# A change to a kernel

A Trainium2 kernel in raw Bass. Each change is traced through the code before it is run; then its result is given, and at the end why.

## The inputs

The reference program's inputs, by name, type and shape:

~~~text
x: float32 [64, 256, 256]
ctx_1024: float32 [64, 77, 256]
mask_BxSxS2_ik0: int32 [64, 256, 77]
g_xattn: float32 [1]
g_ffn: float32 [1]
L0_xattn_W: float32 [256, 256]
L0_xattn_b: float32 [256]
L0_ffn_weight: float32 [256, 256]
~~~

## The kernel

This version passes the check below. Lines that stand in the diff are not repeated here, as marked.

~~~python
from contextlib import ExitStack
import concourse.bass as bass
from concourse import mybir
F32 = mybir.dt.float32
F32R = mybir.dt.float32r
I32 = mybir.dt.int32
ALU = mybir.AluOpType
ACT = mybir.ActivationFunctionType
AX = mybir.AxisListType
P = 128
B = 32
N = 8
R = 4
AHEAD = 5
EPS = 1e-5
ROOT = 16.0
NEG = -1e9
DMA = 16
def flamingo_block(nc: bass.Bass, x: bass.AP, ctx: bass.AP, mask: bass.AP, g_xattn: bass.AP,
                   g_ffn: bass.AP, w_q: bass.AP, b_q: bass.AP, w_ffn: bass.AP, out: bass.AP):
    NB, S, D = x.shape
    K = ctx.shape[1]
    T = S // P
    C = D // P
    assert ROOT * ROOT == D and T == 2 and C == 2 and K <= P and NB % N == 0 and 2 * C * K <= 512 and T * D <= 512
    x_rows = x.rearrange("b (p j) d -> b p j d", j=T)
    out_rows = out.rearrange("b (p j) d -> b p j d", j=T)
    mask_pairs = mask.rearrange("b (p j) k -> p b j k", j=T)
    ctx_keys = ctx.rearrange("b k d -> k b d")
    G = P // B
    H = -(-2 * K // B)
    ctx_cols = ctx.rearrange("b k (i e) -> i (b k) e", i=G)
    wq_rows = w_q.rearrange("(p c) i -> p c i", c=C)
    with ExitStack() as stack:
        def sb(name, shape, dt=F32):
            return stack.enter_context(nc.sbuf_tensor(name, shape, dt))
        def ps(name, shape):
            return stack.enter_context(nc.psum_tensor(name, shape, F32))
        def sem(name):
            return stack.enter_context(nc.semaphore(name))
        ident = sb("ident", [P, P])
        wq_raw = sb("wq_raw", [P, C, D])
        wq_c = sb("wq_c", [P, C, D])
        wf_raw = sb("wf_raw", [P, C, D])
        wf_neg = sb("wf_neg", [P, C, D])
        wf_sign = sb("wf_sign", [P, C, D])
        wf_c = sb("wf_c", [P, C, D])
        wf_t = sb("wf_t", [P, C, D], F32R)
        row_sum = sb("row_sum", [P, 2 * C])
        row_mean = sb("row_mean", [P, 2 * C])
# ... lines 51 to 56 stand in the diff
        eps = sb("eps", [P, T])
        one = sb("one", [P, T])
        x_in = sb("x_in", [P, N, T, D])
        mask_in = sb("mask_in", [P, N, T, K], I32)
        ctx_v = sb("ctx_v", [K, N, D])
        ctx_sq = sb("ctx_sq", [P, 2, H, B, C])
        ctx_t = sb("ctx_t", [P, 2, C, H * B])
        m_sb = sb("m_sb", [P, C, R, K])
        xs = sb("xs", [P, 2, T, D])
        x_t = sb("x_t", [P, 2, C, S])
        neg_mask = sb("neg_mask", [P, 2, T, K])
        neg_l = sb("neg_l", [P, 2, T, K])
        neg_max = sb("neg_max", [P, R, T])
        prob = sb("prob", [P, 2, T, K])
        prob_sum = sb("prob_sum", [P, R, T])
        recip = sb("recip", [P, R, T])
        c1 = sb("c1", [P, R, T])
        p_t = sb("p_t", [K, 2, S])
        x1 = sb("x1", [P, R, T, D])
        x1_hi = sb("x1_hi", [P, 2, C, S], F32R)
        x1_lo = sb("x1_lo", [P, 2, C, S], F32R)
        st1 = sb("st1", [P, R, T, 3])
        ve1 = sb("ve1", [P, R, T])
        rstd1 = sb("rstd1", [P, R, T])
        mr1 = sb("mr1", [P, R, T])
        shift1 = sb("shift1", [P, R, T])
        st2 = sb("st2", [P, R, T, 3])
        ve2 = sb("ve2", [P, R, T])
        rstd2 = sb("rstd2", [P, R, T])
        c2 = sb("c2", [P, R, T])
        ffn_scaled = sb("ffn_scaled", [P, 2, D])
        y = sb("y", [P, R, T, D])
        xt_ps = ps("xt_ps", [P, C, S])
        ctx_ps = ps("ctx_ps", [P, 512])
        l_ps = ps("l_ps", [P, 512])
        pt_ps = ps("pt_ps", [P, 512])
        pv_ps = ps("pv_ps", [P, T, D])
        x1t_ps = ps("x1t_ps", [P, C, S])
        ffn_ps = [ps(f"ffn_ps{j}", [P, 512]) for j in range(T)]
        wq_loaded = sem("wq_loaded")
        bq_loaded = sem("bq_loaded")
        gates_loaded = sem("gates_loaded")
        wf_loaded = sem("wf_loaded")
        ident_ready = sem("ident_ready")
        half_ready = sem("half_ready")
# ... lines 102 to 107 stand in the diff
        wft_ready = sem("wft_ready")
        x_loaded = [sem(f"x_loaded{r}") for r in range(N)]
        mask_loaded = [sem(f"mask_loaded{h}") for h in range(N // 2)]
        ctx_loaded = [sem(f"ctx_loaded{h}") for h in range(N // 2)]
        y_stored = [sem(f"y_stored{r}") for r in range(R)]
        stats1_done = sem("stats1_done")
        ve1_done = sem("ve1_done")
        rstd1_done = sem("rstd1_done")
        mr1_done = sem("mr1_done")
        shift1_done = sem("shift1_done")
        xs_done = sem("xs_done")
# ... lines 119 to 124 stand in the diff
        pt_psum = sem("pt_psum")
        pt_done = sem("pt_done")
        recip_done = sem("recip_done")
        c1_done = sem("c1_done")
        pv_psum = sem("pv_psum")
        x1_done = sem("x1_done")
        stats2_done = sem("stats2_done")
        ve2_done = sem("ve2_done")
        rstd2_done = sem("rstd2_done")
        c2_done = sem("c2_done")
        x1t_psum = sem("x1t_psum")
        hi_done = sem("hi_done")
        lo_done = sem("lo_done")
        ffn_psum = sem("ffn_psum")
        ffn_scaled_done = sem("ffn_scaled_done")
        y_done = sem("y_done")
        y_last_done = sem("y_last_done")
        sq_loaded = [sem(f"sq_loaded{h}") for h in range(2)]
        keys_psum = sem("keys_psum")
        keys_done = sem("keys_done")
        m_psum = sem("m_psum")
        m_done = sem("m_done")
        def at_least(eng, s, value):
            if not isinstance(value, int) or value > 0:
                eng.wait_ge(s, value)
        def landed(t0, n, ring=N):
            return t0 * (DMA // ring) + DMA * (n // ring + 1)
        def squares(t0, n):
            return not isinstance(t0, int) or 4 <= t0 + n < NB - 2
        def sq_landed(t0, n):
            return t0 * (G * DMA // 4) + G * DMA * (n // 4)
        def exists(t0, n):
            return not isinstance(t0, int) or 0 <= t0 + n < NB
# ... lines 158 to 168 stand in the diff
            for t in range(LAST, END):
                slot(t - t % N, t % N)
        block = stack.enter_context(nc.Block())
        @block.sync
        def _(sp):
            def load_x(t0, n):
                sp.dma_start(x_in[:, n % N], x_rows[t0 + n]).then_inc(x_loaded[n % N], DMA)
            def load_mask(t0, n):
                i = n % N
                sp.dma_start(mask_in[:, i:i + 2],
                             mask_pairs[:, bass.ds(t0 + n, 2)]).then_inc(mask_loaded[i // 2], DMA)
            def load_ctx(t0, n):
                i = n % N
                sp.dma_start(ctx_v[:, i:i + 2],
                             ctx_keys[:, bass.ds(t0 + n, 2)]).then_inc(ctx_loaded[i // 2], DMA)
            load_x(0, 0)
            load_ctx(0, 0)
            load_x(0, 1)
            load_mask(0, 0)
            load_x(0, 2)
            load_ctx(0, 2)
            load_x(0, 3)
            load_mask(0, 2)
            load_x(0, 4)
            def load_squares(t0, n):
                h = n // 2 % 2
                for i in range(G):
                    keys = ctx_cols[i][bass.ds((t0 + n) * K, H * B)].rearrange("(h s) e -> s h e", s=B)
                    sp.dma_start(ctx_sq[i * B:(i + 1) * B, h].rearrange("p h r c -> p h (r c)"),
                                 keys).then_inc(sq_loaded[h], DMA)
            def slot(t0, r):
                t = t0 + r
                if exists(t0, r + AHEAD):
                    at_least(sp, x1_done, t - 2)
                    load_x(t0, r + AHEAD)
                if r % 2 == 0 and exists(t0, r + 4):
                    at_least(sp, pv_psum, t - 2)
                    at_least(sp, negmask_done, t - 2)
                    load_ctx(t0, r + 4)
                    load_mask(t0, r + 4)
                    if squares(t0, r + 4):
                        at_least(sp, keys_done, t + 2)
                        load_squares(t0, r + 4)
                if exists(t0, r - 3):
                    i = (r - 3) % R
                    at_least(sp, y_done, t - 2)
                    at_least(sp, y_last_done, t - 2)
                    sp.dma_start(out_rows[t - 3], y[:, i]).then_inc(y_stored[i], DMA)
            pipeline(sp, slot)
            for i in range(R):
                sp.wait_ge(y_stored[i], DMA * (NB // R))
        @block.gpsimd
        def _(pool):
            pool.memset(ident[:], 0.0).then_inc(ident_ready, 1)
            pool.memset(minus_half[:], -0.5).then_inc(half_ready, 1)
            pool.memset(eps[:], D * EPS).then_inc(half_ready, 1)
            pool.memset(one[:], 1.0 / ROOT).then_inc(half_ready, 1)
            pool.wait_ge(ident_ready, 1)
            pool.affine_select(out=ident[:], in_=ident[:], compare_op=ALU.not_equal, fill=1.0, base=0,
                               pattern=[[-1, P]], channel_multiplier=1).then_inc(ident_ready, 1)
            pool.wait_ge(half_ready, 3)
            def add_eps(st, ve, i, k, stats, ve_done):
                pool.wait_ge(stats, k)
                pool.tensor_tensor(ve[:, i], st[:, i, :, 2], eps[:], ALU.add).then_inc(ve_done, 1)
            def power(ve, res, i, k, ve_done, res_done):
                pool.wait_ge(ve_done, k)
                pool.tensor_tensor(res[:, i], ve[:, i], minus_half[:], ALU.pow).then_inc(res_done, 1)
            def negmask(n):
                pool.tensor_scalar(neg_mask[:, n % 2], mask_in[:, n % N], -1.0, NEG, ALU.add,
                                   ALU.mult).then_inc(negmask_done, 1)
            def shift(i, k):
                pool.wait_ge(rstd1_done, k)
                pool.tensor_tensor(mr1[:, i], st1[:, i, :, 1], rstd1[:, i], ALU.mult).then_inc(mr1_done, 1)
                pool.wait_ge(mr1_done, k)
                pool.tensor_tensor(shift1[:, i], one[:], mr1[:, i], ALU.subtract).then_inc(shift1_done, 1)
            def norm1(n):
# ... lines 245 to 257 stand in the diff
                    add_eps(st1, ve1, (r + 3) % R, t + 4, stats1_done, ve1_done)
                    power(ve1, rstd1, (r + 3) % R, t + 4, ve1_done, rstd1_done)
                    shift((r + 3) % R, t + 4)
                if exists(t0, r - 3):
                    i = (r - 3) % R
                    pool.wait_ge(ffn_scaled_done, t - 2)
                    if exists(t0, r - 7):
                        pool.wait_ge(y_stored[i], landed(t0, r - 7, R))
                    pool.tensor_tensor(y[:, i, T - 1], ffn_scaled[:, (r - 3) % 2], x1[:, i, T - 1],
                                       ALU.add).then_inc(y_last_done, 1)
                if exists(t0, r - 2):
                    i = (r - 2) % R
                    add_eps(st2, ve2, i, t - 1, stats2_done, ve2_done)
                    power(ve2, rstd2, i, t - 1, ve2_done, rstd2_done)
                if exists(t0, r + 1):
                    pool.wait_ge(mask_loaded[(r + 1) % N // 2], landed(t0, r + 1))
                    at_least(pool, logits_done, t)
                if exists(t0, r - 2):
                    pool.wait_ge(rstd2_done, t - 1)
# ... lines 277 to 283 stand in the diff
                if j == 0:
                    act.wait_ge(shift1_done, t0 + n + 1)
                    act.wait_ge(x_loaded[n % N], landed(t0, n))
                    at_least(act, xt_psum, t0 + n - 1)
                act.activation(xs[:, n % 2, j], x_in[:, n % N, j], ACT.Identity,
                               scale=rstd1[:, n % R, j:j + 1],
                               bias=shift1[:, n % R, j:j + 1]).then_inc(xs_done, 1)
            def keys_step(pair, count):
# ... lines 292 to 309 stand in the diff
                    ins = act.activation(wf_t[:, i], ffn_ps[i][:, 0:D], ACT.Copy)
                ins.then_inc(wft_ready, 1)
            def transposed_x(t0, n):
# ... lines 313 to 333 stand in the diff
                    at_least(act, y_last_done, t - 4)
                    act.activation(ffn_scaled[:, (r - 3) % 2], ffn_ps[T - 1][:, 0:D], ACT.Copy,
                                   scale=c2[:, (r - 3) % R, T - 1:T]).then_inc(ffn_scaled_done, 1)
                if exists(t0, r + 2):
                    scale_rows(t0, r + 2, 0)
                if exists(t0, r - 2):
                    act.wait_ge(x1t_psum, t - 1)
# ... lines 341 to 355 stand in the diff
                    m_step(1, (r // 2 + 1) % 2, t + 3)
                if exists(t0, r + 1):
# ... lines 358 to 364 stand in the diff
                dve.bn_stats(st[:, k].rearrange("p j s -> p (j s)"),
                             src[:, i].rearrange("p j d -> p d j")).then_inc(done, 1)
            def stats1(n):
                dve.wait_ge(x_loaded[n], DMA)
                moments(x_in, st1, n, n, stats1_done)
            step = [0]
            def prepared(ins):
# ... lines 372 to 381 stand in the diff
                                                              None, ALU.mult)))
# ... lines 383 to 412 stand in the diff
                    dve.wait_ge(x1_done, t - 1)
                    if exists(t0, r - 6):
# ... lines 415 to 422 stand in the diff
                    dve.wait_ge(c2_done, t - 2)
                    if exists(t0, r - 7):
                        dve.wait_ge(y_stored[i], landed(t0, r - 7, R))
                    for j in range(T - 1):
                        ins = dve.scalar_tensor_tensor(out=y[:, i, j], in0=ffn_ps[j][:, 0:D],
# ... lines 428 to 476 stand in the diff
                for c in range(C):
                    for b in range(2):
                        at = (c * 2 + b) * K
                        ins = pe.transpose(ctx_ps[:, at:at + K],
# ... lines 481 to 491 stand in the diff
                for _ in range(n):
                    pe.transpose(x1t_ps[:, 0, 0:P], ident[:], ident[:])
            pe.wait_ge(ident_ready, 2)
            warm_up(16)
            pe.wait_ge(ctx_loaded[0], DMA)
            keys_step(0)
# ... lines 498 to 503 stand in the diff
                    for o in range(C):
                        ins = pe.transpose(ffn_ps[i][:, o * P:(o + 1) * P], wf_c[:, o, i * P:(i + 1) * P],
                                           ident[:])
                ins.then_inc(wft_psum, 1)
            def transpose_x(t0, n):
                pe.wait_ge(xs_done, T * (t0 + n + 1))
                at_least(pe, xt_done, t0 + n)
                for c in range(C):
                    for j in range(T):
# ... lines 513 to 535 stand in the diff
                        pe.wait_ge(m_done, t + 2)
                    at_least(pe, logits_done, t)
                if exists(t0, r - 2):
                    pe.wait_ge(x1_done, t - 1)
                    at_least(pe, lo_done, t - 2)
                for j in range(T):
                    for c in range(C):
                        last = (j, c) == (T - 1, C - 1)
                        if exists(t0, r):
                            ins = pe.matmul(l_ps[:, j * K:(j + 1) * K],
                                            x_t[:, r % 2, c, j * P:(j + 1) * P], m_sb[:, c, r % R],
                                            start=(c == 0), stop=(c == C - 1))
                            if last:
                                ins.then_inc(l_psum, 1)
                        if exists(t0, r - 2):
                            ins = pe.transpose(x1t_ps[:, c, j * P:(j + 1) * P],
# ... lines 552 to 569 stand in the diff
                    m_step(1, (r // 2 + 1) % 2, t + 3, t + 3)
                if exists(t0, r + 1):
                    transpose_x(t0, r + 1)
                if exists(t0, r - 2):
                    pe.wait_ge(lo_done, t - 1)
                    if isinstance(t, int) and t == 2:
                        pe.wait_ge(wft_ready, 1)
                    at_least(pe, y_done, t - 2)
                    at_least(pe, ffn_scaled_done, t - 2)
                    for j in range(T):
                        for n, part in enumerate((x1_hi, x1_lo)):
                            for c in range(C):
                                ins = pe.matmul(ffn_ps[j][:, 0:D], part[:, r % 2, c, j * P:(j + 1) * P],
# ... lines 583 to 589 stand in the diff
    import concourse.bacc as _bacc
    from concourse import mybir as _mybir
    from concourse.bass_utils import run_bass_kernel_spmd as _run
    nc = _bacc.Bacc("TRN2", target_bir_lowering=False, num_devices=1)
    arrays, args = {}, []
    for name in _INS:
        a = _np.ascontiguousarray(inputs[name])
        arrays[f"in_{name}_dram"] = a
        args.append(nc.dram_tensor(f"in_{name}_dram", a.shape, _mybir.dt.from_np(a.dtype), kind="ExternalInput").ap())
    out = nc.dram_tensor("out_0_dram", inputs["x"].shape, _mybir.dt.float32, kind="ExternalOutput").ap()
    flamingo_block(nc, *args, out)
    r = _run(nc, [arrays], core_ids=[0])
    return r.results[0]["out_0_dram"]
~~~

## The check

Each version is built for the chip and then run in the instruction-level simulator with its race detector on. The run must end, and the outputs must be finite and agree with the reference within bounds. A version can fail by a data race, a semaphore race, a deadlock, NaN or inf, wrong values, a read of memory that it has not written, or a refusal by the build. The simulator fills memory that was never written with NaN and refuses most reads of bytes that still belong to an earlier tile.

## Change 1, to the kernel above

~~~diff
--- before.py
+++ after.py
@@ -51,6 +51,8 @@
         bq_col = sb("bq_col", [P, C])
         g_raw = sb("g_raw", [P, 2])
         g_tanh = sb("g_tanh", [P, 2])
+        first_exp = sb("first_exp", [P, T])
+        wq_copy = sb("wq_copy", [P, D])
         gate_attn = sb("gate_attn", [P, T])
         gate_ffn = sb("gate_ffn", [P, T])
         minus_half = sb("minus_half", [P, T])
@@ -102,6 +104,7 @@
         gate_ready = sem("gate_ready")
         tanh_ready = sem("tanh_ready")
         prep_step = sem("prep_step")
+        wq_sum_done = sem("wq_sum_done")
         wq_ready = sem("wq_ready")
         wf_ready = sem("wf_ready")
         wft_psum = sem("wft_psum")
@@ -119,6 +122,7 @@
         negmask_done = sem("negmask_done")
         xt_psum = sem("xt_psum")
         xt_done = sem("xt_done")
+        xt_half_done = sem("xt_half_done")
         l_psum = sem("l_psum")
         logits_done = sem("logits_done")
         exp_done = sem("exp_done")
@@ -158,11 +162,9 @@
         FIRST = N
         LAST = NB - N
         END = NB + 3
-        def pipeline(eng, slot, after={}):
-            for t in range(FIRST):
+        def pipeline(eng, slot, begin=0):
+            for t in range(begin, FIRST):
                 slot(t - t % N, t % N)
-                if t in after:
-                    after[t]()
             with eng.Fori(FIRST // N, LAST // N) as group:
                 for r in range(N):
                     slot(group * N, r)
@@ -245,13 +247,22 @@
                 add_eps(st1, ve1, n, n + 1, stats1_done, ve1_done)
                 power(ve1, rstd1, n, n + 1, ve1_done, rstd1_done)
                 shift(n, n + 1)
+            def norm1_later(n):
+                add_eps(st1, ve1, n % R, n + 1, stats1_done, ve1_done)
+                power(ve1, rstd1, n % R, n + 1, ve1_done, rstd1_done)
+                shift(n % R, n + 1)
             norm1(0)
             norm1(1)
             pool.wait_ge(mask_loaded[0], DMA)
             negmask(0)
+            negmask(1)
             norm1(2)
-            def gates():
-                pool.wait_ge(gate_ready, 2)
+            norm1(3)
+            pool.wait_ge(mask_loaded[1], DMA)
+            pool.wait_ge(logits_done, 1)
+            negmask(2)
+            norm1_later(4)
+            pool.wait_ge(gate_ready, 2)
             def slot(t0, r):
                 t = t0 + r
                 if exists(t0, r + 3):
@@ -277,7 +288,7 @@
                     pool.tensor_tensor(c2[:, i], rstd2[:, i], gate_ffn[:], ALU.mult).then_inc(c2_done, 1)
                 if exists(t0, r + 1):
                     negmask(r + 1)
-            pipeline(pool, slot, {1: gates})
+            pipeline(pool, slot, 2)
         @block.scalar
         def _(act):
             def scale_rows(t0, n, j):
@@ -292,18 +303,24 @@
                 act.wait_ge(keys_psum, count)
                 act.activation(ctx_t[:, pair, :, 0:2 * K], ctx_ps[:, 0:C * 2 * K].rearrange("p (c k) -> p c k", c=C),
                                ACT.Copy).then_inc(keys_done, 2)
-            def m_step(c, pair, count):
+            def m_step(c, pair, count, psum=ctx_ps):
                 act.wait_ge(m_psum, count)
                 act.activation(m_sb[:, c, 2 * pair:2 * pair + 2],
-                               ctx_ps[:, 0:2 * K].rearrange("p (b k) -> p b k", b=2),
+                               psum[:, 0:2 * K].rearrange("p (b k) -> p b k", b=2),
                                ACT.Copy, scale=-ROOT).then_inc(m_done, 1)
             act.dma_start(wq_raw[:], wq_rows).then_inc(wq_loaded, DMA)
             act.dma_start(bq_col[:], b_q.rearrange("(p c) -> p c", c=C)).then_inc(bq_loaded, DMA)
+            act.wait_ge(half_ready, 3)
+            act.activation(first_exp[:], one[:], ACT.Exp)
             act.dma_start(wf_raw[:], w_ffn.rearrange("(c p) i -> p c i", c=C)).then_inc(wf_loaded, DMA)
             act.dma_start(g_raw[:, 0:1], g_xattn.partition_broadcast(P)).then_inc(gates_loaded, DMA)
             act.dma_start(g_raw[:, 1:2], g_ffn.partition_broadcast(P)).then_inc(gates_loaded, DMA)
+            act.wait_ge(wq_loaded, DMA)
+            act.activation(wq_copy[:], wq_raw[:, 1], ACT.Copy,
+                           accum_out=row_sum[:, 1:2]).then_inc(wq_sum_done, 1)
             keys_step(0, 1)
             m_step(0, 0, 1)
+            m_step(1, 0, 2, pt_ps)
             def ffn_weights():
                 act.wait_ge(wft_psum, 1)
                 for i in range(C):
@@ -313,21 +330,41 @@
                 act.wait_ge(xt_psum, t0 + n + 1)
                 at_least(act, l_psum, t0 + n - 1)
                 act.activation(x_t[:, n % 2], xt_ps[:], ACT.Copy).then_inc(xt_done, 1)
-            transposed_x(0, 0)
-            m_step(1, 0, 2)
+            def transposed_half(n):
+                act.wait_ge(xt_psum, n + 1)
+                act.activation(x_t[:, n, 0], xt_ps[:, 0], ACT.Copy).then_inc(xt_done, 1)
+            def exps(t0, r):
+                t = t0 + r
+                act.wait_ge(logits_done, t + 1)
+                at_least(act, pt_psum, t - 1)
+                for j in range(T):
+                    ins = act.activation(prob[:, r % 2, j], neg_l[:, r % 2, j], ACT.Exp, scale=-1.0,
+                                         bias=neg_max[:, r % R, j:j + 1],
+                                         accum_out=prob_sum[:, r % R, j:j + 1])
+                ins.then_inc(exp_done, 1)
+            def transposed_p(t0, n):
+                act.wait_ge(pt_psum, t0 + n + 1)
+                at_least(act, pv_psum, t0 + n - 1)
+                act.activation(p_t[:, n % 2], pt_ps[0:K, 0:S], ACT.Copy).then_inc(pt_done, 1)
+            transposed_half(0)
+            transposed_half(1)
+            exps(0, 0)
+            act.wait_ge(gates_loaded, 2 * DMA)
+            act.activation(g_tanh[:], g_raw[:], ACT.Tanh).then_inc(tanh_ready, 1)
+            keys_step(1, 2)
+            transposed_p(0, 0)
+            exps(0, 1)
+            m_step(0, 1, 3)
+            transposed_x(0, 2)
+            m_step(1, 1, 4)
             for j in range(T):
-                scale_rows(0, 1, j)
-            def gates():
-                act.wait_ge(gates_loaded, 2 * DMA)
-                act.activation(g_tanh[:], g_raw[:], ACT.Tanh).then_inc(tanh_ready, 1)
+                scale_rows(0, 3, j)
             def slot(t0, r):
                 t = t0 + r
                 if exists(t0, r - 1):
-                    act.wait_ge(pt_psum, t)
-                    at_least(act, pv_psum, t - 2)
-                    act.activation(p_t[:, (r - 1) % 2], pt_ps[0:K, 0:S], ACT.Copy).then_inc(pt_done, 1)
+                    transposed_p(t0, r - 1)
                 if r % 2 == 0 and exists(t0, r + 2) and not squares(t0, r + 2):
-                    keys_step((r // 2 + 1) % 2, 2 if t == 0 else 3)
+                    keys_step((r // 2 + 1) % 2, 3)
                 if exists(t0, r - 3):
                     act.wait_ge(c2_done, t - 2)
                     act.wait_ge(ffn_psum, t - 2)
@@ -341,15 +378,9 @@
                     at_least(act, ffn_psum, t - 3)
                     act.activation(x1_hi[:, r % 2], x1t_ps[:], ACT.Copy).then_inc(hi_done, 1)
                 if exists(t0, r):
-                    act.wait_ge(logits_done, t + 1)
-                    at_least(act, pt_psum, t - 1)
-                    for j in range(T):
-                        ins = act.activation(prob[:, r % 2, j], neg_l[:, r % 2, j], ACT.Exp, scale=-1.0,
-                                             bias=neg_max[:, r % R, j:j + 1],
-                                             accum_out=prob_sum[:, r % R, j:j + 1])
-                    ins.then_inc(exp_done, 1)
-                if isinstance(t, int) and t == 0:
-                    gates()
+                    exps(t0, r)
+                if isinstance(t, int) and t == 2:
+                    ffn_weights()
                 if r % 2 == 0 and exists(t0, r + 2):
                     m_step(0, (r // 2 + 1) % 2, t + 3)
                 if r % 2 == 1 and exists(t0, r + 1):
@@ -358,7 +389,7 @@
                     transposed_x(t0, r + 1)
                 if exists(t0, r + 2):
                     scale_rows(t0, r + 2, 1)
-            pipeline(act, slot, {1: ffn_weights})
+            pipeline(act, slot, 2)
         @block.vector
         def _(dve):
             def moments(src, st, i, k, done):
@@ -372,10 +403,59 @@
                 step[0] += 1
                 ins.then_inc(prep_step, 1)
                 return step[0]
+            def stats1_later(n):
+                dve.wait_ge(x_loaded[n], DMA)
+                dve.wait_ge(mr1_done, n - R + 1)
+                moments(x_in, st1, n, n % R, stats1_done)
+            def scale_rows(n):
+                dve.wait_ge(shift1_done, n + 1)
+                at_least(dve, xt_psum, n - 1)
+                for j in range(T):
+                    dve.tensor_scalar(xs[:, n % 2, j], x_in[:, n, j], rstd1[:, n, j:j + 1], shift1[:, n, j:j + 1],
+                                      ALU.mult, ALU.add).then_inc(xs_done, 1)
+            def transposed_half(n):
+                dve.wait_ge(xt_psum, n + 1)
+                dve.tensor_copy(x_t[:, n, 1], xt_ps[:, 1]).then_inc(xt_half_done, 1)
+            def logits(t0, r):
+                t = t0 + r
+                dve.wait_ge(l_psum, t + 1)
+                dve.wait_ge(negmask_done, t + 1)
+                at_least(dve, exp_done, t - 1)
+                for j in range(T):
+                    ins = dve.tensor_tensor_reduce(out=neg_l[:, r % 2, j],
+                                                   in0=l_ps[:, j * K:(j + 1) * K],
+                                                   in1=neg_mask[:, r % 2, j], scale=1.0, scalar=3.0e38,
+                                                   op0=ALU.add, op1=ALU.min,
+                                                   accum_out=neg_max[:, r % R, j:j + 1])
+                ins.then_inc(logits_done, 1)
+            def prob_recip(t0, n):
+                dve.wait_ge(exp_done, t0 + n + 1)
+                dve.reciprocal(recip[:, n % R], prob_sum[:, n % R]).then_inc(recip_done, 1)
+            def attn_scale(t0, n):
+                dve.wait_ge(recip_done, t0 + n + 1)
+                dve.tensor_tensor(c1[:, n % R], recip[:, n % R], gate_attn[:], ALU.mult).then_inc(c1_done, 1)
+            def residual1(t0, n):
+                i = n % R
+                dve.wait_ge(pv_psum, t0 + n + 1)
+                dve.wait_ge(c1_done, t0 + n + 1)
+                at_least(dve, y_last_done, t0 + n - 3)
+                for j in range(T):
+                    ins = dve.scalar_tensor_tensor(out=x1[:, i, j], in0=pv_ps[:, j],
+                                                   scalar=c1[:, i, j:j + 1],
+                                                   in1=x_in[:, n % N, j],
+                                                   op0=ALU.mult, op1=ALU.add)
+                ins.then_inc(x1_done, 1)
+            def transposed_keys(t0, n):
+                h = n // 2 % 2
+                dve.wait_ge(sq_loaded[h], sq_landed(t0, n))
+                dve.wait_ge(m_psum, t0 + n - 1)
+                dve.transpose(ctx_t[:, h].rearrange("p c (h s) -> p h c s", s=B),
+                              ctx_sq[:, h].rearrange("p h r c -> p h c r")).then_inc(keys_done, 2)
             stats1(0)
             dve.wait_ge(wq_loaded, DMA)
-            dve.wait_ge(prep_step, prepared(dve.tensor_reduce(row_sum[:, 0:C], wq_raw[:], AX.X, ALU.add)))
+            dve.wait_ge(prep_step, prepared(dve.tensor_reduce(row_sum[:, 0:1], wq_raw[:, 0], AX.X, ALU.add)))
             dve.wait_ge(bq_loaded, DMA)
+            dve.wait_ge(wq_sum_done, 1)
             dve.wait_ge(prep_step, prepared(dve.tensor_tensor(row_sum[:, 0:C], row_sum[:, 0:C], bq_col[:],
                                                               ALU.subtract)))
             dve.wait_ge(prep_step, prepared(dve.tensor_scalar(row_mean[:, 0:C], row_sum[:, 0:C], 1.0 / D,
@@ -383,30 +463,40 @@
             for c in range(C):
                 ins = dve.tensor_scalar(wq_c[:, c], wq_raw[:, c], row_mean[:, c:c + 1], None, ALU.subtract)
             ins.then_inc(wq_ready, 1)
-            dve.wait_ge(shift1_done, 1)
+            stats1(1)
+            scale_rows(0)
+            transposed_half(0)
+            scale_rows(1)
+            stats1(2)
+            logits(0, 0)
+            transposed_half(1)
+            dve.wait_ge(wf_loaded, DMA)
+            dve.wait_ge(prep_step, prepared(dve.tensor_scalar(wf_neg[:], wf_raw[:], 0.0, None, ALU.is_lt)))
+            signs = prepared(dve.scalar_tensor_tensor(out=wf_sign[:], in0=wf_raw[:], scalar=0.0, in1=wf_neg[:],
+                                                      op0=ALU.is_gt, op1=ALU.subtract))
+            logits(0, 1)
+            scale_rows(2)
+            stats1(3)
+            dve.wait_ge(tanh_ready, 1)
             for j in range(T):
-                dve.tensor_scalar(xs[:, 0, j], x_in[:, 0, j], rstd1[:, 0, j:j + 1], shift1[:, 0, j:j + 1],
-                                  ALU.mult, ALU.add).then_inc(xs_done, 1)
-            stats1(1)
-            stats1(2)
-            def sign_weights():
-                dve.wait_ge(wf_loaded, DMA)
-                dve.wait_ge(prep_step, prepared(dve.tensor_scalar(wf_neg[:], wf_raw[:], 0.0, None, ALU.is_lt)))
-                dve.wait_ge(prep_step, prepared(dve.scalar_tensor_tensor(out=wf_sign[:], in0=wf_raw[:],
-                                                                         scalar=0.0, in1=wf_neg[:],
-                                                                         op0=ALU.is_gt, op1=ALU.subtract)))
-                dve.wait_ge(prep_step, prepared(dve.tensor_reduce(row_sum[:, C:2 * C], wf_sign[:], AX.X, ALU.add)))
-                dve.wait_ge(prep_step, prepared(dve.tensor_scalar(row_mean[:, C:2 * C], row_sum[:, C:2 * C],
-                                                                  1.0 / D, None, ALU.mult)))
-                for c in range(C):
-                    ins = dve.tensor_scalar(wf_c[:, c], wf_sign[:, c], row_mean[:, C + c:C + c + 1], None,
-                                            ALU.subtract)
-                ins.then_inc(wf_ready, 1)
-                dve.wait_ge(tanh_ready, 1)
-                for j in range(T):
-                    dve.tensor_copy(gate_attn[:, j:j + 1], g_tanh[:, 0:1])
-                    ins = dve.tensor_scalar(gate_ffn[:, j:j + 1], g_tanh[:, 1:2], ROOT, None, ALU.mult)
-                    ins.then_inc(gate_ready, 1)
+                dve.tensor_copy(gate_attn[:, j:j + 1], g_tanh[:, 0:1])
+                ins = dve.tensor_scalar(gate_ffn[:, j:j + 1], g_tanh[:, 1:2], ROOT, None, ALU.mult)
+                ins.then_inc(gate_ready, 1)
+            prob_recip(0, 0)
+            dve.wait_ge(gate_ready, 2)
+            attn_scale(0, 0)
+            residual1(0, 0)
+            dve.wait_ge(prep_step, signs)
+            dve.wait_ge(prep_step, prepared(dve.tensor_reduce(row_sum[:, C:2 * C], wf_sign[:], AX.X, ALU.add)))
+            dve.wait_ge(prep_step, prepared(dve.tensor_scalar(row_mean[:, C:2 * C], row_sum[:, C:2 * C],
+                                                              1.0 / D, None, ALU.mult)))
+            for c in range(C):
+                ins = dve.tensor_scalar(wf_c[:, c], wf_sign[:, c], row_mean[:, C + c:C + c + 1], None,
+                                        ALU.subtract)
+            ins.then_inc(wf_ready, 1)
+            stats1_later(4)
+            transposed_keys(0, 4)
+            stats1_later(5)
             def slot(t0, r):
                 t = t0 + r
                 if exists(t0, r - 2):
@@ -415,8 +505,7 @@
                         dve.wait_ge(ve2_done, t - 5)
                     moments(x1, st2, (r - 2) % R, (r - 2) % R, stats2_done)
                 if exists(t0, r - 1):
-                    dve.wait_ge(exp_done, t)
-                    dve.reciprocal(recip[:, (r - 1) % R], prob_sum[:, (r - 1) % R]).then_inc(recip_done, 1)
+                    prob_recip(t0, r - 1)
                 if exists(t0, r - 3):
                     i = (r - 3) % R
                     dve.wait_ge(ffn_psum, t - 2)
@@ -428,49 +517,23 @@
                                                        scalar=c2[:, i, j:j + 1], in1=x1[:, i, j],
                                                        op0=ALU.mult, op1=ALU.add)
                     ins.then_inc(y_done, 1)
+                if exists(t0, r - 1):
+                    attn_scale(t0, r - 1)
                 if exists(t0, r):
-                    dve.wait_ge(l_psum, t + 1)
-                    dve.wait_ge(negmask_done, t + 1)
-                    at_least(dve, exp_done, t - 1)
-                if exists(t0, r - 1):
-                    i = (r - 1) % R
-                    dve.wait_ge(recip_done, t)
-                    dve.tensor_tensor(c1[:, i], recip[:, i], gate_attn[:], ALU.mult).then_inc(c1_done, 1)
-                if exists(t0, r):
-                    for j in range(T):
-                        ins = dve.tensor_tensor_reduce(out=neg_l[:, r % 2, j],
-                                                       in0=l_ps[:, j * K:(j + 1) * K],
-                                                       in1=neg_mask[:, r % 2, j], scale=1.0, scalar=3.0e38,
-                                                       op0=ALU.add, op1=ALU.min,
-                                                       accum_out=neg_max[:, r % R, j:j + 1])
-                    ins.then_inc(logits_done, 1)
+                    logits(t0, r)
                 if exists(t0, r - 2):
                     dve.wait_ge(hi_done, t - 1)
                     dve.tensor_tensor(x1_lo[:, r % 2], x1t_ps[:], x1_hi[:, r % 2].bitcast(F32),
                                       ALU.subtract).then_inc(lo_done, 1)
                 if exists(t0, r - 1):
-                    i = (r - 1) % R
-                    dve.wait_ge(pv_psum, t)
-                    dve.wait_ge(c1_done, t)
-                    at_least(dve, y_last_done, t - 4)
-                    for j in range(T):
-                        ins = dve.scalar_tensor_tensor(out=x1[:, i, j], in0=pv_ps[:, j],
-                                                       scalar=c1[:, i, j:j + 1],
-                                                       in1=x_in[:, (r - 1) % N, j],
-                                                       op0=ALU.mult, op1=ALU.add)
-                    ins.then_inc(x1_done, 1)
-                if isinstance(t, int) and t == 0:
-                    stats1(3)
+                    residual1(t0, r - 1)
                 if exists(t0, r + 4):
                     dve.wait_ge(x_loaded[(r + 4) % N], landed(t0, r + 4))
                     at_least(dve, mr1_done, t + 1)
                     moments(x_in, st1, (r + 4) % N, (r + 4) % R, stats1_done)
                 if r % 2 == 1 and exists(t0, r + 3) and squares(t0, r + 3):
-                    h = (r + 3) // 2 % 2
-                    dve.wait_ge(sq_loaded[h], sq_landed(t0, r + 3))
-                    dve.wait_ge(m_psum, t + 2)
-                    dve.transpose(ctx_t[:, h].rearrange("p c (h s) -> p h c s", s=B), ctx_sq[:, h].rearrange("p h r c -> p h c r")).then_inc(keys_done, 2)
-            pipeline(dve, slot, {0: sign_weights})
+                    transposed_keys(t0, r + 3)
+            pipeline(dve, slot, 2)
         @block.tensor
         def _(pe):
             def keys_step(n):
@@ -481,11 +544,12 @@
                                            ctx_v[:, n + b].rearrange("k (p c) -> k c p", c=C)[:, c],
                                            ident[0:K, 0:K])
                 ins.then_inc(keys_psum, 1)
-            def m_step(c, pair, keys, count):
+            def m_step(c, pair, keys, count, psum=ctx_ps):
                 pe.wait_ge(keys_done, keys)
-                at_least(pe, m_done, count - 1)
+                if psum is ctx_ps:
+                    at_least(pe, m_done, count - 1)
                 for o in range(C):
-                    ins = pe.matmul(ctx_ps[:, 0:2 * K], wq_c[:, o, c * P:(c + 1) * P], ctx_t[:, pair, o, 0:2 * K],
+                    ins = pe.matmul(psum[:, 0:2 * K], wq_c[:, o, c * P:(c + 1) * P], ctx_t[:, pair, o, 0:2 * K],
                                     start=(o == 0), stop=(o == C - 1))
                 ins.then_inc(m_psum, 1)
             def warm_up(n):
@@ -498,6 +562,7 @@
             warm_up(6)
             pe.wait_ge(wq_ready, 1)
             m_step(0, 0, 2, 1)
+            m_step(1, 0, 2, 2, pt_ps)
             def ffn_weights():
                 pe.wait_ge(wf_ready, 1)
                 for i in range(C):
@@ -513,23 +578,55 @@
                         ins = pe.transpose(xt_ps[:, c, j * P:(j + 1) * P],
                                            xs[:, n % 2, j, c * P:(c + 1) * P], ident[:])
                 ins.then_inc(xt_psum, 1)
+            def logits(t0, r):
+                t = t0 + r
+                for j in range(T):
+                    for c in range(C):
+                        ins = pe.matmul(l_ps[:, j * K:(j + 1) * K], x_t[:, r % 2, c, j * P:(j + 1) * P],
+                                        m_sb[:, c, r % R], start=(c == 0), stop=(c == C - 1))
+                ins.then_inc(l_psum, 1)
+            def transpose_p(t0, n):
+                pe.wait_ge(exp_done, t0 + n + 1)
+                at_least(pe, pt_done, t0 + n)
+                for j in range(T):
+                    ins = pe.transpose(pt_ps[0:K, j * P:(j + 1) * P], prob[:, n % 2, j], ident[:])
+                ins.then_inc(pt_psum, 1)
+            def values(t0, n):
+                i = n % N
+                pe.wait_ge(pt_done, t0 + n + 1)
+                pe.wait_ge(ctx_loaded[i // 2], landed(t0, n))
+                at_least(pe, x1_done, t0 + n)
+                for j in range(T):
+                    ins = pe.matmul(pv_ps[:, j], p_t[:, n % 2, j * P:(j + 1) * P], ctx_v[:, i],
+                                    start=True, stop=True)
+                ins.then_inc(pv_psum, 1)
+            def pair_keys(t0, n):
+                pe.wait_ge(ctx_loaded[n % N // 2], landed(t0, n))
+                pe.wait_ge(m_done, t0 + n)
+                keys_step(n % N)
             transpose_x(0, 0)
-            m_step(1, 0, 2, 2)
-            def pair_keys(t0, r):
-                pe.wait_ge(ctx_loaded[(r + 2) % N // 2], landed(t0, r + 2))
-                pe.wait_ge(m_done, t0 + r + 2)
-                keys_step((r + 2) % N)
+            warm_up(2)
+            pe.wait_ge(xt_done, 1)
+            pe.wait_ge(xt_half_done, 1)
+            pe.wait_ge(m_done, 2)
+            logits(0, 0)
+            transpose_x(0, 1)
+            pair_keys(0, 2)
+            pe.wait_ge(xt_done, 2)
+            pe.wait_ge(xt_half_done, 2)
+            pe.wait_ge(logits_done, 1)
+            logits(0, 1)
+            transpose_p(0, 0)
+            m_step(0, 1, 4, 3)
+            values(0, 0)
+            transpose_x(0, 2)
+            m_step(1, 1, 4, 4)
             def slot(t0, r):
                 t = t0 + r
-                begins = isinstance(t, int) and t == 0
                 if exists(t0, r - 1):
-                    pe.wait_ge(exp_done, t)
-                    at_least(pe, pt_done, t - 1)
-                    for j in range(T):
-                        ins = pe.transpose(pt_ps[0:K, j * P:(j + 1) * P], prob[:, (r - 1) % 2, j], ident[:])
-                    ins.then_inc(pt_psum, 1)
-                if r % 2 == 0 and exists(t0, r + 2) and not squares(t0, r + 2) and not begins:
-                    pair_keys(t0, r)
+                    transpose_p(t0, r - 1)
+                if r % 2 == 0 and exists(t0, r + 2) and not squares(t0, r + 2):
+                    pair_keys(t0, r + 2)
                 if exists(t0, r):
                     pe.wait_ge(xt_done, t + 1)
                     if r % 2 == 0:
@@ -552,18 +649,10 @@
                                                x1[:, (r - 2) % R, j, c * P:(c + 1) * P], ident[:])
                             if last:
                                 ins.then_inc(x1t_psum, 1)
-                if begins:
-                    warm_up(8)
-                    pair_keys(t0, r)
                 if exists(t0, r - 1):
-                    i = (r - 1) % N
-                    pe.wait_ge(pt_done, t)
-                    pe.wait_ge(ctx_loaded[i // 2], landed(t0, r - 1))
-                    at_least(pe, x1_done, t - 1)
-                    for j in range(T):
-                        ins = pe.matmul(pv_ps[:, j], p_t[:, (r - 1) % 2, j * P:(j + 1) * P], ctx_v[:, i],
-                                        start=True, stop=True)
-                    ins.then_inc(pv_psum, 1)
+                    values(t0, r - 1)
+                if isinstance(t, int) and t == 2:
+                    ffn_weights()
                 if r % 2 == 0 and exists(t0, r + 2):
                     m_step(0, (r // 2 + 1) % 2, t + 4, t + 3)
                 if r % 2 == 1 and exists(t0, r + 1):
@@ -583,7 +672,7 @@
                                                 wf_t[:, c], start=(n == 0 and c == 0),
                                                 stop=(n == 1 and c == C - 1))
                     ins.then_inc(ffn_psum, 1)
-            pipeline(pe, slot, {1: ffn_weights})
+            pipeline(pe, slot, 2)
 _INS = ["x", "ctx_1024", "mask_BxSxS2_ik0", "g_xattn", "g_ffn", "L0_xattn_W", "L0_xattn_b", "L0_ffn_weight"]
 def kernel(**inputs):
     import numpy as _np
~~~

### Trace

1. The diff, in order.
- New SBUF `first_exp` [P,T] and `wq_copy` [P,D], about 1 KiB per partition. New semaphores `wq_sum_done` and `xt_half_done`.
- `pipeline` loses `after` and gains `begin`. Pool, ACT, DVE and PE start at slot 2; SP keeps slot 0.
- Pool: negmask 0 to 2 and norms 0 to 4 go ahead of the slots.
- ACT: an early Exp, a Copy with `accum_out=row_sum[:, 1:2]`, and `m_step(1, 0, 2, pt_ps)`. Slots 0 and 1 are written out, `transposed_half` included.
- DVE: helpers are factored out and slots 0 and 1 written out. `transposed_half` reads `xt_ps[:, 1]`.
- PE: `m_step` may target `pt_ps`, and slots 0 and 1 are written out.

2. Weight sums. DVE writes `row_sum[:, 0:1]` and ACT writes `row_sum[:, 1:2]`, which are disjoint bytes. Is column 1 ready for the `bq_col` subtract? `dve.wait_ge(wq_sum_done, 1)` stands before it, and that increment sits on the accumulating instruction. Each side waits for `wq_loaded` at 16. The early Exp reads `one` after `half_ready` reaches 3, which needs all three memsets.

3. `pt_ps` borrowed for M. PE writes columns 0:2K, and ACT reads them at `m_psum` 2 and raises `m_done` to 2. Can `transpose_p(0, 0)` overwrite them early? PE passes `pe.wait_ge(m_done, 2)` before `logits(0, 0)`, hence before that transpose. `ctx_ps` still holds the product for c=0 when c=1 runs, but c=1 goes to the other bank. `pair_keys(0, 2)` rewrites `ctx_ps` only after `m_done` 2.

4. Second key pair. ACT's `keys_step(1, 2)` brings `keys_done` from 2 to 4. PE `m_step(0, 1, 4, 3)` waits for 4, and `m_step(1, 1, 4, 4)` waits for `m_done` 3. Could DVE's `transposed_keys(0, 4)` supply the 4 instead? It waits for `m_psum` 3, which PE raises only after passing `keys_done` 4. At that point both reads of `ctx_t[:, 0]` are over. SP has issued squares 4 in its slot 0 after `keys_done` 2, so `sq_landed(0, 4)` = 64 is reached. PE at slot 2 then asks for 6, which matches.

5. `xs` and statistics. DVE makes xs 0, 1 and 2 (`xs_done` 2, 4, 6) and ACT makes 3 (8). Can ACT's increments meet PE's wait for 6? ACT first passes `transposed_x(0, 2)`, which waits for `xt_psum` 3, and that follows `xs_done` 6. Reuse of xs slot 0 by n=2 waits for `xt_psum` 1, and slot 1 by n=3 waits for 2.

6. Ring of R=4. `norm1_later(4)` overwrites `rstd1[:, 0]` and `shift1[:, 0]`. Their reader outside Pool is xs 0, and `logits_done` 1 implies it finished. Norm 5 in Pool's slot 2 waits for `stats1_done` 6. `stats1_later(5)` follows `logits(0, 1)` on DVE, which depends on xs 1. `st1[:, 0]` and `st1[:, 1]` are rewritten after `mr1_done` 1 and 2.

7. Masks. `negmask(1)` uses the other half and the same DMA, already waited for. `negmask(2)` reuses half 0 after `logits_done` 1. Slot 2 makes negmask 3 after `logits_done` 2. The counts meet DVE's `negmask_done >= t + 1`.

8. Deadlock run.
- PE `logits(0,0)` needs `xt_done` 1, `xt_half_done` 1 and `m_done` 2. All precede any ACT or DVE wait on logits.
- DVE `logits(0,0)` needs negmask 0. Pool's earlier norms need statistics 0 and 1, and both precede it on DVE. DVE `scale_rows(2)` needs norm 2, fed by `stats1(2)` ahead of it.
- ACT then runs exps(0), Tanh, `keys_step(1,2)` and `transposed_p(0,0)`. PE supplies `keys_psum` 2 before `logits(0,1)` and `pt_psum` 1 after it. PE `values(0,0)` needs `pt_done` 1.
- DVE's gates need `tanh_ready`; `residual1(0,0)` needs `pv_psum` 1. No cycle appears.
- Slot 2: ACT reaches `ffn_weights` after exps(2). PE reaches it after `values(0,1)`. `wf_ready` was raised before DVE's slot 2. PE waits for `wft_ready` only later in that slot. No cycle here either.

9. Gates. `attn_scale(0, 0)` now reads `gate_attn` on the writing engine. `dve.wait_ge(gate_ready, 2)` closes it: the final increment is on an instruction behind both copies, and ScalarE and VectorE queues are FIFO.

10. The split copy of `xt_ps`. The tensor is [P, C, S] fp32 with C=2 and S=T·P=256, so it is 2·256·4 = 2048 bytes, exactly one bank. ACT runs `act.activation(x_t[:, n, 0], xt_ps[:, 0], ACT.Copy)` and DVE runs `dve.tensor_copy(x_t[:, n, 1], xt_ps[:, 1])`. Both wait for the same `xt_psum >= n + 1`. Does another wait order the two reads? For n=0, ACT's preceding work is `m_step(1, 0, 2, pt_ps)` and DVE's is `scale_rows(1)`'s predecessor, `scale_rows(0)`. Neither waits for the other's `xt_done` or `xt_half_done`; only PE waits on those. For n=1, DVE runs `logits(0, 0)` first, which does not wait for ACT's second half, and ACT's `transposed_half(1)` waits for no DVE logits. Both pairs are unordered.

11. Is this harmless because both are reads? The bytes are disjoint and nothing is written, so it is not an ordinary race. The Trainium skill on PSUM, though, says that collisions are by bank and quadrant, not by address, and names a ScalarE read against a VectorE read, even at disjoint columns, as raising the error. Both accesses span all 128 partitions, so every quadrant is shared. The before version kept such readers apart: `ffn_ps[0]` goes to DVE and `ffn_ps[T - 1]` to ACT as separate 512-column tensors, and `x1t_ps` is read by DVE only after `hi_done`. In slots 2 and later, one ACT instruction copies the whole of `xt_ps`. So the conflict is confined to n=0 and n=1.

12. Remaining accesses. PE rewrites `xt_ps` for n=1 after both halves: `transpose_x(0, 1)` follows `xt_done` 1 and `xt_half_done` 1, and n=2 follows 2 and 2. `x_t[:, 0]` is rewritten for n=2 after `l_psum` 1. `l_ps` reuse waits for `logits_done` 1. `x1t_ps` warm-ups precede its first real use on the same engine. Space grows by about 1 KiB, and the operands are ordinary for their engines.

13. Weighing. Counts, ring reuse and progress close everywhere visible. The one open place is the unordered ACT and DVE access to one bank at `transposed_half(0)`, the first slot's data. The doubt is whether the check treats two reads of one bank as a conflict; if it does not, the version should pass. The forecast is a PSUM bank conflict, held with moderate confidence.

Verdict before the run: it fails with a data race (chance of passing: 45 in 100).

### Result

The version failed with a data race.

~~~text
PsumBankConflict: PSUM bank conflict (core 0): Activation READ(xt_ps) and the earlier DVE READ(xt_ps) both use PSUM bank 0, partitions 0-31, and nothing orders them: the earlier instruction is DVE instruction #10 and engine Activation is only synchronized with DVE instructions through #9.
Prior Instruction I-1613 : DVE TensorCopy wait:S[xt_psum]>=1 out=[dt.float32@x_t_set+256:[[1024, 128], [1, 256]]] in=[dt.float32@xt_ps_set+256:[[512, 128], [1, 256]]]  update:S[xt_half_done]++1
Current Instruction I-994 : ACT Activation wait:S[xt_psum]>=1 out=[dt.float32@x_t_set:[[1024, 128], [1, 256]]] in=[dt.float32@xt_ps_set:[[512, 128], [1, 256]], 0, 1, 0] func=ActivationFunctionType.Copy  update:S[xt_done]++1
~~~

## Trying a fix

Steps 10 and 11 found this fault. The message confirms it for `transposed_half(0)`: ACT and DVE, both at `xt_psum` 1, read `xt_ps` in bank 0, and Activation is synchronized only through DVE #9 while the copy is #10. A repair must cover both calls; one DVE wait on `xt_done` does.

~~~diff
--- before.py
+++ after.py
@@ -416,4 +416,5 @@
             def transposed_half(n):
                 dve.wait_ge(xt_psum, n + 1)
+                dve.wait_ge(xt_done, n + 1)
                 dve.tensor_copy(x_t[:, n, 1], xt_ps[:, 1]).then_inc(xt_half_done, 1)
             def logits(t0, r):
~~~

`xt_done` sits on the ACT copy itself, so DVE now reads the bank after ACT has finished, for n=0 and n=1. ACT's path to either copy needs only DVE work placed earlier, so no cycle arises. Increments 2 and 3 of `xt_done` follow PE's transposes, which wait for the same count, so the new waits do not race. A fault hidden behind the first conflict remains the main risk; a pass is more likely. Chance of passing: 83 in 100.

The patched version passed the check.

The pass confirms that the conflict is gone, and nothing later stopped the run; the patched version was not run on a chip. The wait cures the fault: DVE reads the bank after ACT's copy has completed. It gives up the overlap of the two half copies, for n=0 and n=1, but keeps the split. A wait on `xt_half_done` in ACT's `transposed_half` would be another place.

## Why change 1 failed

The deciding rule, from the message and the Trainium skill's PSUM page, is that two engines must be ordered per bank and quadrant, reads included. In the passing kernel one ACT instruction copied all of `xt_ps`, so no second reader existed.

A run on a chip could go wrong too (none was made): the skill page measured a ScalarE read with a VectorE read at `PSUM_COLLISION`, mostly with wrong data, when the accesses overlap.

The trace in hindsight. Step 10 found the unordered pairs and the one-bank size. Step 11 decided the case by citing the rule by bank and quadrant that covers two reads.

The doubt left in step 13, whether the check counts two reads of one bank, is settled: it does. Step 13 names only `transposed_half(0)` as the open place; by steps 10 and 11 the pair at n=1 was open as well. Most of the progress and ring arguments of steps 3 to 9 were not reached by the failing run, which stopped at the first `transposed_half`. The patched version's pass, which keeps all of those lines and adds one wait, is consistent with them.

To carry over. When a PSUM evacuation done by one instruction is split between ScalarE and VectorE, add up the tensor's bytes per partition. If both halves touch one 2 KiB bank in a shared 32-partition quadrant, look for waits that order the two accesses, directly or through another engine, even though both only read disjoint columns.
